# A change to a kernel

A Trainium2 kernel in raw Bass. Each change is traced through the code before it is run; then its result is given, and at the end why.

## The inputs

The reference program's inputs, by name, type and shape:

~~~text
L0_attn_x: float32 [32, 512, 256]
L0_attn_dn_g: float32 [256]
L0_attn_dn_b: float32 [256]
L0_attn_gates_w: float32 [256, 768]
L0_attn_gates_b: float32 [768]
L0_attn_lr_w: float32 [256, 1]
L0_attn_lr_b: float32 [1]
L0_attn_out_w: float32 [256, 256]
L0_attn_out_b: float32 [256]
L0_attn_mn_g: float32 [256]
L0_attn_mn_b: float32 [256]
L0_attn_w1: float32 [256, 256]
L0_attn_b1: float32 [256]
L0_attn_w2: float32 [256, 256]
L0_attn_b2: float32 [256]
L0_ffn_w_gate: int32 [768, 256]
L0_ffn_w_up: int32 [768, 256]
L0_ffn_w_down: int32 [256, 768]
~~~

## The kernel

This version passes the check below. Parts that the changes do not touch are left out, as marked.

~~~python
from contextlib import ExitStack
import concourse.bass as bass
from concourse import mybir
ALU = mybir.AluOpType
ACT = mybir.ActivationFunctionType
F32 = mybir.dt.float32
F32R = mybir.dt.float32r
I32 = mybir.dt.int32
P = 128
EPS = 1e-5
QUANT = 1.0 / 127.0
SUB = 32
A0, A1, A2, S0, FG, FU, FO0, FO1 = range(8)
def wait(eng, sem, value):
    if isinstance(value, int) and value <= 0:
        return
    eng.wait_ge(sem, value)
def delta_block_kernel(nc, x, dn_g, dn_b, gates_w, gates_b, lr_w, lr_b, out_w, out_b, mn_g, mn_b,
                       w1, b1, w2, b2, w_gate, w_up, w_down, out):
    NS, T, C = x.shape
    H = w_gate.shape[0]
    TB, CB, HB = T // P, C // P, H // P
# ... lines 23 to 27 left out
    NSUB = T // SUB
# ... lines 29 to 32 left out
    xhT_d = nc.dram_tensor("xhT_scratch", [NS, P, 2 * CB * T], F32, kind="Internal").ap()
# ... lines 34 to 46 left out
    with ExitStack() as ctx:
        def sb(name, shape, dt=F32, c=ctx):
            return c.enter_context(nc.sbuf_tensor(name, shape, dt))
        held = []
        def sem(name):
            held.append(nc.alloc_semaphore(name=name))
            return held[-1]
# ... lines 54 to 59 left out
        ps = ctx.enter_context(nc.psum_tensor("ps", [P, 8, 512], F32))
# ... lines 61 to 80 left out
        xhT = sb("xhT", [P, 2, CB, T], F32R)
# ... lines 82 to 89 left out
        late = sb("late", [P, 6, T])
# ... lines 91 to 109 left out
        def split_matmul(pe, dst, a2, a_at, b2, b_at, start, stop, before=None, **kw):
# ... lines 111 to 122 left out
        def invert_step(eng, lanes, m, q):
# ... lines 124 to 130 left out
                eng.reciprocal(inv_diag, low[:, 0:SUB * SUB:SUB + 1]).then_inc(dinv, 1)
                return
            if q == 1:
                eng.wait_ge(dinv, m + 1)
                eng.tensor_tensor(low3, low3, inv_diag.unsqueeze(2).broadcast_to([P, SUB, SUB]), ALU.mult).then_inc(scaled_, 1)
                return
            j, half = (q - 2) // 2, q % 2
            n, w = SUB - 1 - j, j + 1
            t3 = tmp[:, 0:n * w].rearrange("p (r c) -> p r c", c=w)
            if half == 0:
                if j == 0:
                    eng.wait_ge(scaled_, m + 1)
                wait(eng, subd, m * (SUB - 1) + j)
                eng.tensor_tensor(t3, low3[:, j + 1:SUB, j:j + 1].broadcast_to([P, n, w]),
                                  inv3[:, j:j + 1, 0:w].broadcast_to([P, n, w]), ALU.mult).then_inc(prod, 1)
            else:
                eng.wait_ge(prod, m * (SUB - 1) + j + 1)
                eng.tensor_tensor(inv3[:, j + 1:SUB, 0:w], inv3[:, j + 1:SUB, 0:w], t3,
                                  ALU.subtract).then_inc(subd, 1)
        def invert_flip(eng, lanes, m, done):
            low, inv, subd = lanes[0], lanes[1], lanes[-1]
            eng.wait_ge(subd, (SUB - 1) * (m + 1))
            eng.tensor_copy(low[:, :].rearrange("p (r c) -> p r c", c=SUB),
                            inv[:, :].rearrange("p (r c) -> p c r", c=SUB)).then_inc(done, 1)
        def lane_sems(tag):
            return tuple(sem(what + tag) for what in ("low_in", "inv_zero", "dinv", "low_scaled", "prod", "subd"))
        def load_diag(sp, n, done):
            diag = bass.AP(tensor=gg_d.tensor, offset=gg_d[n].offset + OFF, ap=[[GW + 1, P], [P, TB], [1, 1]])
            with nc.allow_non_contiguous_dma(reason="one diagonal"):
                sp.dma_start(dg[:, :].unsqueeze(2), diag).then_inc(done, 16)
        def key_scales(pool, n, loaded_, n_loaded, made, count):
            ri, r = rho[:, n % 2, 0, :], rho[:, n % 2, 1, :]
            s_, b_, l_ = (rs[:, n % 2, q, :] for q in range(3))
            pool.wait_ge(loaded_, n_loaded)
            pool.tensor_tensor(ri, dg[:, :], mhalf4[:, :], ALU.pow).then_inc(made[0], 1)
            pool.wait_ge(made[0], count)
            pool.tensor_tensor(r, dg[:, :], ri, ALU.mult).then_inc(made[1], 1)
            pool.tensor_tensor(l_, scal[:, n, S_LR, :], ri, ALU.mult)
            pool.wait_ge(made[1], count)
            pool.tensor_tensor(s_, scal[:, n, S_S, :], r, ALU.mult)
            pool.tensor_tensor(b_, scal[:, n, S_B, :], r, ALU.mult).then_inc(made[2], 1)
        def keep_busy(pe, bank, count):
            for _ in range(count):
                pe.matmul(ps[:, bank, 0:P], ones[:, :], ones[:, :], start=True, stop=True)
        gates_v = gates_w.rearrange("(k p) o -> p k o", p=P)
        def col(v):
            return v.rearrange("(k p) -> p k", p=P)
        def row(v):
            return v.rearrange("(a c) -> a c", a=1)
        dcol = sb("dcol", [P, 2, CB])
        with ExitStack() as pre:
            KW = C + 2
            wall = sb("wallk", [P, CB, KW], c=pre)
            brow = sb("browk", [1, 2], c=pre)
            diff = sb("diff", [P, CB], c=pre)
            diff_bc = sb("diff_bc", [P, CB, P], c=pre)
            wg = sb("wgk", [P, CB, C], c=pre)
            kcol = sb("kcol", [P, CB], c=pre)
            kbias = sb("kbias", [P, 2, CB], c=pre)
            spare = sb("spare", [P, TB], c=pre)
            lrow = sb("lrow", [P, 2], c=pre)
            wlr = sb("wlr", [P, CB, 2], c=pre)
            wkT = sb("wkT", [P, CB, C], c=pre)
# ... lines 194 to 199 stand in the diff
            wg_done, kcol_ps, kcol_done = sem("wg_done"), sem("kcol_ps"), sem("kcol_done")
            kbias_done = sem("kbias_done")
            lrow_ps, lrow_done, wlr_done = sem("lrow_ps"), sem("lrow_done"), sem("wlr_done")
            wkT_ps, wkT_ev, s_ps, s_hi, s_lo = sem("wkT_ps"), sem("wkT_ev"), sem("s_ps"), sem("s_hi"), sem("s_lo")
            lr_hi, lr_lo = sem("lr_hi"), sem("lr_lo")
            id_done, x32_zero = sem("id_done"), sem("x32_zero")
            T0, P0, G0 = 0, 2, 4
            def setup_sp(sp):
                load_x(sp, 0)
                with nc.allow_non_contiguous_dma(reason="a few columns, once"):
                    sp.dma_start(wall[:, :, 0:C], gates_v[:, :, C:2 * C]).then_inc(loaded, 16)
                    sp.dma_start(dcol[:, 0, :], col(dn_g)).then_inc(loaded, 16)
                    sp.dma_start(dcol[:, 1, :], col(dn_b)).then_inc(loaded, 16)
                    sp.dma_start(kbias[:, 0, :], col(gates_b)[:, CB:2 * CB]).then_inc(loaded, 16)
                    sp.wait_ge(pads, 2)
                    sp.dma_start(wall[:, :, C:C + 1], lr_w.rearrange("(k p) o -> p k o", p=P)).then_inc(loaded, 16)
                    sp.dma_start(brow[:, 0:1], row(lr_b)).then_inc(loaded, 16)
            def setup_pool(pool):
                pool.memset(wall[:, :, C:KW], 0.0).then_inc(pads, 1)
                pool.memset(brow[:, :], 0.0).then_inc(pads, 1)
                pool.memset(ones[:, :], 1.0).then_inc(ones_set, 1)
                pool.wait_ge(ones_set, 1)
                pool.affine_select(out=ident[:, :], in_=ones[:, :], compare_op=ALU.is_equal, fill=0.0,
                                   base=0, pattern=[[-1, P]], channel_multiplier=1).then_inc(id_done, 1)
                pool.memset(upper[:, :], 0.0).then_inc(zeroed, 1)
                pool.wait_ge(zeroed, 1)
                for a in range(QPB - 1):
                    pool.memset(upper[a * SUB:(a + 1) * SUB, (a + 1) * SUB:P], -1.0).then_inc(minus, 1)
                pool.wait_ge(minus, QPB - 1)
                pool.memset(eps4[:, :], EPS)
                pool.memset(mhalf4[:, :], -0.5)
                pool.memset(zero4[:, :], 0.0)
                pool.memset(one4[:, :], 1.0)
                pool.memset(x32[:, :, :], 0.0).then_inc(x32_zero, 1)
                pool.memset(xT32[:, :, :], 0.0).then_inc(x32_zero, 1)
                pool.wait_ge(x32_zero, 2)
                pool.wait_ge(id_done, 1)
            def setup_dve(dve):
                dve.wait_ge(ones_set, 1)
                dve.wait_ge(loaded, 6 * 16)
                dve.tensor_tensor(diff[:, :], dcol[:, 1, :], dcol[:, 0, :], ALU.subtract).then_inc(diff_done, 1)
                dve.wait_ge(diff_done, 1)
                for k in range(CB):
                    dve.tensor_scalar(diff_bc[:, k, :], ones[:, :], diff[:, k:k + 1], None,
                                      ALU.mult).then_inc(diff_bc_done, 1)
                for k in range(CB):
                    dve.tensor_scalar(wg[:, k, :], wall[:, k, 0:C], dcol[:, 0, k:k + 1], None, ALU.mult).then_inc(wg_done, 1)
                dve.tensor_scalar(kbias[:, 1, :], kbias[:, 0, :], 1.0 / C, None, ALU.mult).then_inc(kbias_done, 1)
            def setup_kcol(dve):
                dve.wait_ge(kbias_done, 1)
                dve.wait_ge(kcol_ps, 1)
                dve.scalar_tensor_tensor(out=kcol[:, :], in0=ps[:, P0, 0:CB], scalar=1.0 / C, in1=kbias[:, 1, :],
                                         op0=ALU.mult, op1=ALU.add).then_inc(kcol_done, 1)
            def setup_lr(dve):
                dve.wait_ge(lrow_ps, 1)
                dve.tensor_scalar(lrow[:, :], ps[:, P0 + 1, 0:2], 1.0 / C, None, ALU.mult).then_inc(lrow_done, 1)
                dve.wait_ge(lrow_done, 1)
                for k in range(CB):
                    dve.scalar_tensor_tensor(out=wlr[:, k, :], in0=wall[:, k, C:KW], scalar=dcol[:, 0, k:k + 1],
# ... lines 259 to 264 stand in the diff
                    dve.tensor_tensor(pT2[q][1][:, :, 0:2], wlr[:, :, :], pT2[q][0][:, :, 0:2].bitcast(F32),
                                      ALU.subtract).then_inc(lr_lo, 1)
            def s_bank():
                return ps[:, G0 + 1, :].rearrange("p (k c) -> p k c", c=C)
            def setup_s(dve):
                dve.wait_ge(s_hi, 1)
                dve.tensor_tensor(s2[1][:, :, :], s_bank(), s2[0][:, :, :].bitcast(F32), ALU.subtract).then_inc(s_lo, 1)
            def setup_act(act):
                act.wait_ge(ones_set, 1)
                act.activation(spare[:, :], ones[:, 0:TB], ACT.Identity)
                act.wait_ge(wkT_ps, 1)
                act.wait_ge(kcol_done, 1)
                for o in range(CB):
                    act.activation(wkT[:, o, :], ps[:, G0, o * C:(o + 1) * C], ACT.Identity, scale=1.0,
                                   bias=kcol[:, o:o + 1]).then_inc(wkT_ev, 1)
            def act_s(act):
                act.wait_ge(s_ps, 1)
                act.activation(s2[0][:, :, :], s_bank(), ACT.Copy).then_inc(s_hi, 1)
            def setup_pe(pe):
                pe.wait_ge(ones_set, 1)
                keep_busy(pe, G0 + 3, 14)
                pe.wait_ge(loaded, 6 * 16)
                pe.wait_ge(ones_set, 1)
                pe.wait_ge(diff_done, 1)
                for o in range(CB):
                    for k in range(CB):
                        mm = pe.matmul(ps[:, P0, o:o + 1], wall[:, k, o * P:(o + 1) * P], diff[:, k:k + 1],
                                       start=(k == 0), stop=(k == CB - 1))
                mm.then_inc(kcol_ps, 1)
                pe.wait_ge(id_done, 1)
                pe.wait_ge(wg_done, CB)
                for o in range(CB):
                    for k in range(CB):
                        mm = pe.transpose(ps[:, G0, o * C + k * P:o * C + (k + 1) * P], wg[:, k, o * P:(o + 1) * P], ident[:, :])
                mm.then_inc(wkT_ps, 1)
                keep_busy(pe, G0 + 3, 6)
                pe.wait_ge(diff_bc_done, CB)
                for k in range(CB):
                    pe.matmul(ps[:, P0 + 1, 0:2], diff_bc[:, k, :], wall[:, k, C:KW], start=(k == 0), stop=False)
                pe.matmul(ps[:, P0 + 1, 0:2], ones[0:1, :], brow[:, :], start=False, stop=True).then_inc(lrow_ps, 1)
                pe.wait_ge(wkT_ev, CB)
                for m in range(CB):
                    for o in range(CB):
                        mm = pe.matmul(ps[:, G0 + 1, m * C:(m + 1) * C], wkT[:, o, m * P:(m + 1) * P], wkT[:, o, :],
                                       start=(o == 0), stop=(o == CB - 1))
                mm.then_inc(s_ps, 1)
            xk = sb("xk", [P, 3, TB, C], c=pre)
            bst = sb("bst", [P, 2, TB, 6], c=pre)
            mv = sb("mv", [P, 2, TB, 2], c=pre)
# ... lines 314 to 319 stand in the diff
            lstep, ln_rest = sems("lstep", 6), sem("ln_rest")
            xhT_ps, xhT_hi, xhT_lo = sems("xhT_ps", CB), sems("xhT_hi", CB), sems("xhT_lo", CB)
            pT_ps, pT_hi, pT_lo = sems("pT_ps", CB), sems("pT_hi", CB), sems("pT_lo", CB)
            g_ps, g_act, g_dve = sem("g_ps"), sem("g_act"), sem("g_dve")
            def load_x(sp, n):
                sp.dma_start(xk[:, n % 3, :, :], x_v[n]).then_inc(x_in[n % 3], 16)
            def store_xhT(sp, n):
                for k in range(CB):
                    sp.wait_ge(xhT_lo[k], n + 1)
                sp.dma_start(xhT_d[n], xhTk[n % 3][:, :, :, :].bitcast(F32).rearrange("p h k t -> p (h k t)")).then_inc(xhT_out[n % 3], 16)
            def store_gram(sp, n):
                if n < NS - 1:
                    sp.wait_ge(g_act, n + 1)
                    sp.wait_ge(g_dve, n + 1)
                for a in range(QPB):
                    sp.dma_start(low_v[n][a], ggk[n % 2][a * SUB:(a + 1) * SUB, OFF:GW].rearrange("p (j c) -> p j c", c=P)
                                 [:, :, a * SUB:(a + 1) * SUB]).then_inc(low_out[n % 2], 16)
                sp.dma_start(gg_d[n], ggk[n % 2]).then_inc(gg_out[n % 2], 16)
            def keys_sp(sp):
                for n in range(1, 3):
                    load_x(sp, n)
                sp.wait_ge(xh_done, 1)
                load_x(sp, 3)
                store_xhT(sp, 0)
                for n in range(NS):
                    if n >= 2:
                        store_gram(sp, n - 2)
                    if n + 4 < NS:
                        sp.wait_ge(xh_done, n + 2)
                        load_x(sp, n + 4)
                    if n + 1 < NS:
                        store_xhT(sp, n + 1)
                    if n < INTS_FIRST:
                        load_weights(sp, n)
                    elif n < INTS_FIRST + INTS:
                        load_ints(sp, n - INTS_FIRST)
                    if n == GROUP + 2:
                        load_low(sp)
                    if n == INV_LAST + 1:
                        store_inv(sp)
                    if n == INV_LAST + 2:
                        load_first(sp)
            def stats(dve, n):
                dve.wait_ge(x_in[n % 3], 16 * (n // 3 + 1))
                wait(dve, ln_rest, n - 1)
                for j in range(TB):
                    bn = dve.bn_stats(bst[:, 0, j, :], xk[:, n % 3, j, :])
                bn.then_inc(bn_done, 1)
                dve.wait_ge(bn_done, n + 1)
                dve.tensor_copy(bst[:, 1, :, :], bst[:, 0, :, :]).then_inc(bn_copied, 1)
                dve.wait_ge(bn_copied, n + 1)
                for j in range(TB):
                    agg = dve.bn_aggr(mv[:, n % 2, j, :], bst[:, 1, j, :])
                agg.then_inc(mv_done, 1)
            def dve_xhT(dve, n):
                for k in range(CB):
                    dve.wait_ge(xhT_hi[k], n + 1)
                    dve.tensor_tensor(xhTk2[n % 3][1][:, k, :], ps[:, T0 + k, :], xhTk2[n % 3][0][:, k, :].bitcast(F32),
                                      ALU.subtract).then_inc(xhT_lo[k], 1)
            def dve_pT(dve, n):
                for k in range(CB):
                    dve.wait_ge(pT_hi[k], n + 1)
                    dve.tensor_tensor(pT2[n % 2][1][:, k, 2:2 + T], ps[:, P0 + k, :], pT2[n % 2][0][:, k, 2:2 + T].bitcast(F32),
                                      ALU.subtract).then_inc(pT_lo[k], 1)
            grams = ps[:, G0:G0 + TB, :]
            def blocks(n):
                return ggk[n % 2].rearrange("p (j c) -> p j c", c=P)
            def stored(eng, n):
                wait(eng, gg_out[n % 2], 16 * (n // 2))
                wait(eng, low_out[n % 2], 16 * QPB * (n // 2))
            def act_g(act, n):
                act.wait_ge(g_ps, n + 1)
                stored(act, n)
                act.activation(ggk[n % 2][:, P:P + 2 * C].rearrange("p (j c) -> p j c", c=C), grams[:, 2:4, 2:2 + C], ACT.Copy)
                act.activation(blocks(n)[:, LOWER + 2, :], grams[:, 2, 2 + C:2 + C + P], ACT.Copy)
                act.activation(scal[:, n, S_LR, 2:4].unsqueeze(2), grams[:, 2:4, 0:1], ACT.Copy).then_inc(g_act, 1)
            def dve_g(dve, n):
                dve.wait_ge(g_ps, n + 1)
                stored(dve, n)
                dve.tensor_copy(blocks(n)[:, 0:LOWER + 2:LOWER + 1, :], grams[:, 1, 2:2 + C].rearrange("p (j c) -> p j c", c=P))
                dve.tensor_copy(blocks(n)[:, LOWER - 1:LOWER + 4:4, :],
                                grams[:, 0, 2 + P:2 + P + C].rearrange("p (j c) -> p j c", c=P))
                dve.tensor_copy(blocks(n)[:, LOWER, :], grams[:, 0, 2:2 + P])
                dve.tensor_copy(scal[:, n, S_LR, 0:2].unsqueeze(2), grams[:, 0:2, 0:1]).then_inc(g_dve, 1)
            def keys_dve(dve):
                stats(dve, 0)
                setup_dve(dve)
# ... lines 407 to 415 stand in the diff
                    dve_pT(dve, n)
                    if n + 1 < NS:
                        dve_xhT(dve, n + 1)
                    if n + 3 < NS:
                        stats(dve, n + 3)
                    prep_dve(dve, n - PREP)
                    if n == INV_FIRST - 1:
                        for q in range(2):
                            invert_step(dve, lanes0, 0, q)
                dve_g(dve, NS - 2)
                dve_g(dve, NS - 1)
            def act_xhT(act, n):
                wait(act, xhT_out[n % 3], 16 * (n // 3))
# ... lines 429 to 438 stand in the diff
                    wait(act, xhT_ps[k], n)
                for j in range(TB):
                    op = act.activation(xh[:, j, :], xk[:, n % 3, j, :], ACT.Identity,
                                        scale=scal[:, n, S_S, j:j + 1], bias=scal[:, n, S_B, j:j + 1])
                op.then_inc(xh_done, 1)
            def keys_act(act):
                make_xh(act, 0)
                act_s(act)
                act_xhT(act, 0)
                make_xh(act, 1)
                for n in range(NS):
                    if n >= 2:
                        act_g(act, n - 2)
                    act_pT(act, n)
                    if n + 1 < NS:
                        act_xhT(act, n + 1)
                    if n + 2 < NS:
                        make_xh(act, n + 2)
                    prep_act(act, n - PREP)
                act_g(act, NS - 2)
                act_g(act, NS - 1)
            def norms(pool, n):
                m, v = mv[:, n % 2, :, 0], mv[:, n % 2, :, 1]
                L = [lns[:, q, :] for q in range(4)]
                s_, b_, r1, sh = (scal[:, n, q, :] for q in (S_S, S_B, S_R1, S_SH))
                pool.wait_ge(mv_done, n + 1)
                pool.tensor_scalar(L[0], v, 1.0 + EPS, EPS * EPS, ALU.mult, ALU.add).then_inc(lstep[0], 1)
                pool.wait_ge(lstep[0], n + 1)
                pool.tensor_tensor(s_, L[0], mhalf4[:, :], ALU.pow).then_inc(lstep[1], 1)
                pool.wait_ge(lstep[1], n + 1)
                pool.tensor_tensor(L[1], s_, m, ALU.mult).then_inc(lstep[2], 1)
                pool.wait_ge(lstep[2], n + 1)
                pool.tensor_scalar(b_, L[1], -1.0, 1.0, ALU.mult, ALU.add).then_inc(ln_done, 1)
                pool.tensor_scalar(L[2], v, EPS, None, ALU.add).then_inc(lstep[3], 1)
                pool.wait_ge(lstep[3], n + 1)
                pool.tensor_tensor(r1, L[2], mhalf4[:, :], ALU.pow).then_inc(lstep[4], 1)
                pool.wait_ge(lstep[4], n + 1)
                pool.tensor_tensor(L[3], m, r1, ALU.mult).then_inc(lstep[5], 1)
                pool.wait_ge(lstep[5], n + 1)
                pool.tensor_scalar(sh, L[3], -1.0, None, ALU.mult).then_inc(ln_rest, 1)
            def keys_pool(pool):
                for n in range(3):
                    norms(pool, n)
                for n in range(NS):
                    if n + 3 < NS:
                        norms(pool, n + 3)
                    prep_pool(pool, n - PREP)
                    if n == INV_FIRST - 2:
                        invert_start(pool, lanes0, 0)
                    for q in range(2 + INV_EACH * (n - INV_FIRST), 2 + INV_EACH * (n - INV_FIRST + 1)):
                        if 2 <= q < INV_STEPS:
                            invert_step(pool, lanes0, 0, q)
                        elif q == INV_STEPS:
                            invert_flip(pool, lanes0, 0, flipped0)
                key_scales(pool, 0, first_in, 16 * FIRST, first_rho, 1)
            def pe_xhT(pe, n):
# ... lines 495 to 506 stand in the diff
                                 xhTk2[n % 3], [(slice(None), k, slice(None)) for k in range(CB)], True, True,
                                 before=None if m else lambda k: pe.wait_ge(xhT_lo[k], n + 1)).then_inc(pT_ps[m], 1)
            def pe_gram(pe, n):
                wait(pe, g_act, n)
                wait(pe, g_dve, n)
                def row(j, bank, at, c0, w, before=None):
                    return split_matmul(pe, ps[:, G0 + bank, at:at + w],
                                        xhTk2[n % 3], [(slice(None), k, slice(j * P, (j + 1) * P)) for k in range(CB)],
                                        pT2[n % 2], [(slice(None), k, slice(c0, c0 + w)) for k in range(CB)], True, True,
                                        before=before)
# ... lines 517 to 523 stand in the diff
                pe.wait_ge(s_lo, 1)
                for n in range(NS):
                    pe_pT(pe, n)
                    if n + 1 < NS:
# ... lines 528 to 533 stand in the diff
                pe_gram(pe, NS - 1)
                keep_busy(pe, P0, 5)
            lanes0 = (sb("low0", [P, SUB * SUB], c=pre), sb("inv0", [P, SUB * SUB], c=pre),
                      sb("tmp0", [P, SUB // 2 * SUB // 2], c=pre)) + lane_sems("_first")
            inv_out, first_in, first_rho = sem("inv_out_first"), sem("first_in"), sems("first_rho", 3)
            FIRST = 2 * QPB + 4
            INV_FIRST, INV_EACH = GROUP + 4, 4
            INV_LAST = INV_FIRST + (INV_STEPS - 2) // INV_EACH
            flipped0 = sem("flipped_first")
            assert INV_LAST + 2 < NS
            QV = 2 * C
            wqv = sb("wqv", [P, CB, QV], c=pre)
            bqv = sb("bqv", [P, 2, QV // P], c=pre)
            qcol = sb("qcol", [P, QV // P], c=pre)
            mcol = sb("mcol", [P, 3, CB], c=pre)
            wo = sb("wo", [P, CB, C], c=pre)
            w1raw = sb("w1raw", [P, CB, C], c=pre)
            borow = sb("borow", [P, C], c=pre)
            wscaled = sb("wscaled", [P, CB, QV], c=pre)
            wvT = sb("wvT", [P, CB, C], c=pre)
            wqT = sb("wqT", [P, CB, C], c=pre)
            wvo = sb("wvo", [P, CB, C], c=pre)
            wqk = sb("wqk", [P, CB, C], c=pre)
            w1f = sb("w1f", [P, CB, C], c=pre)
            w2f = sb("w2f", [P, CB, C], c=pre)
            b1w = sb("b1w", [P, CB], c=pre)
            w_loaded, ints_in, ints_f = sem("w_loaded"), sem("ints_in"), sem("ints_f")
            scaled = sem("scaled")
            w_shift_ps, w_shift_done, bqv_done = sem("w_shift_ps"), sem("w_shift_done"), sem("bqv_done")
            tq_ps, tq_done, vo_ps, vo_done = sem("tq_ps"), sem("tq_done"), sem("vo_ps"), sem("vo_done")
            qk_ps, qk_done = sem("qk_ps"), sem("qk_done")
            b1_ps, b1_sb, b1_done, w1_done, bo_done = sem("b1_ps"), sem("b1_sb"), sem("b1_done"), sem("w1_done"), sem("bo_done")
            w_split_hi, w_split_done = sem("w_split_hi"), sem("w_split_done")
            LOADS = 11
            whole = ((w2f, w22, None, 0), (w1f, w12, w1_done, CB), (wqk, wqk2, qk_done, 1), (wvo, wvo2, vo_done, 1))
            PREP = 8
            SPLIT_AT = 6
            def piece(q):
                return ps[:, T0 + 1, q * P:(q + 1) * P]
            pieces = ps[:, T0 + 1, :].rearrange("p (q c) -> p q c", c=P)
            def four(t):
                return t.rearrange("p (q c) -> p q c", c=P)
            def load_low(sp):
                lows_stored(sp, GROUP)
                sp.dma_start(lanes0[0][:, :], low_slot[0]).then_inc(lanes0[3], 16)
            def store_inv(sp):
                sp.wait_ge(flipped0, 1)
                sp.dma_start(inv_slot[0], lanes0[1][:, :]).then_inc(inv_out, 16)
                sp.dma_start(invT_slot[0], lanes0[0][:, :]).then_inc(inv_out, 16)
            def load_weights(sp, part):
                small = (
                    (wqv[:, :, 0:C], gates_v[:, :, 0:C]), (wqv[:, :, C:QV], gates_v[:, :, 2 * C:3 * C]),
                    (bqv[:, 0, 0:CB], col(gates_b)[:, 0:CB]), (bqv[:, 0, CB:2 * CB], col(gates_b)[:, 2 * CB:3 * CB]),
                    (mcol[:, 0, :], col(mn_g)), (mcol[:, 1, :], col(mn_b)), (mcol[:, 2, :], col(b1)),
                    (wo[:, :, :], out_w.rearrange("(k p) o -> p k o", p=P)),
                    (w1raw[:, :, :], w1.rearrange("(k p) o -> p k o", p=P)),
                    (w2f[:, :, :], w2.rearrange("(k p) o -> p k o", p=P)),
                    (borow[:, :], row(out_b).partition_broadcast(P)),
                )
                assert len(small) == LOADS
                with nc.allow_non_contiguous_dma(reason="a few columns, once"):
                    for dst, src in small[2 * part:2 * part + 2]:
                        sp.dma_start(dst, src).then_inc(w_loaded, 16)
                if part == 5:
                    sp.dma_start(b2_bc[:, :], row(b2).partition_broadcast(P)).then_inc(ints_in, 16)
# ... lines 599 to 619 left out
            def finish_sp(sp):
                for q in range(3):
                    sp.wait_ge(xhT_out[q], 16 * ((NS + 2 - q) // 3))
                sp.wait_ge(w_loaded, LOADS * 16)
                sp.wait_ge(ints_in, 16 * (INTS + 1))
                sp.wait_ge(first_in, 16 * FIRST)
                store_gram(sp, NS - 2)
            def prep_dve(dve, q):
                if q == 0:
                    dve.wait_ge(bqv_done, 1)
                    dve.wait_ge(w_shift_ps, 1)
                    dve.scalar_tensor_tensor(out=qcol[:, :], in0=ps[:, T0 + 1, 0:QV // P], scalar=1.0 / C, in1=bqv[:, 1, :],
                                             op0=ALU.mult, op1=ALU.add).then_inc(w_shift_done, 1)
                floats = INTS_FIRST + INTS + 1 - PREP
                if floats <= q < floats + 3:
                    dst, src = ((wgf, wgi), (wuf, wui), (wdf, wdi))[q - floats]
                    dve.wait_ge(ints_in, 16 * (INTS + 1))
                    dve.tensor_copy(dst[:, :, :], src[:, :, :]).then_inc(ints_f, 1)
                if SPLIT_AT < q <= SPLIT_AT + len(whole):
                    n = q - SPLIT_AT - 1
                    w, (hi, lo), _, _ = whole[n]
                    dve.wait_ge(w_split_hi, n + 1)
                    dve.tensor_tensor(lo[:, :, :], w[:, :, :], hi[:, :, :].bitcast(F32), ALU.subtract).then_inc(w_split_done, 1)
            def prep_pool(pool, q):
                if q == 2:
                    pool.wait_ge(b1_sb, 1)
                    pool.tensor_tensor(b1f[:, :], b1w[:, :], mcol[:, 2, :], ALU.add).then_inc(b1_done, 1)
            def prep_act(act, q):
                if q == -1:
                    act.wait_ge(w_loaded, LOADS * 16)
                    for k in range(CB):
                        act.activation(wscaled[:, k, :], wqv[:, k, :], ACT.Identity, scale=dcol[:, 0, k:k + 1],
                                       bias=zero4[:, 0:1]).then_inc(scaled, 1)
                if q == 0:
                    act.activation(bqv[:, 1, :], bqv[:, 0, :], ACT.Copy, scale=1.0 / C).then_inc(bqv_done, 1)
                    act.activation(bo_bc[:, :], borow[:, :], ACT.Copy, scale=1.0 / C).then_inc(bo_done, 1)
                if q == 1:
                    for k in range(CB):
                        act.activation(w1f[:, k, :], w1raw[:, k, :], ACT.Identity, scale=mcol[:, 0, k:k + 1],
                                       bias=zero4[:, 0:1]).then_inc(w1_done, 1)
                    act.wait_ge(b1_ps, 1)
                    act.activation(b1w[:, :], piece(0)[:, 0:CB], ACT.Copy).then_inc(b1_sb, 1)
                if q in (2, 3):
                    act.wait_ge(w_shift_done, 1)
                    act.wait_ge(tq_ps, q - 1)
                    for o in range(CB):
                        op = act.activation((wqT, wvT)[q - 2][:, o, :], ps[:, T0 + 1, o * C:(o + 1) * C], ACT.Identity, scale=1.0,
                                            bias=qcol[:, CB * (q - 2) + o:CB * (q - 2) + o + 1])
                    op.then_inc(tq_done, 1)
                if q == 4:
                    act.wait_ge(vo_ps, 1)
                    act.activation(four(wvo[:, :, :].rearrange("p a b -> p (a b)")), pieces, ACT.Copy).then_inc(vo_done, 1)
                if q == 5:
                    act.wait_ge(qk_ps, 1)
                    act.activation(four(wqk[:, :, :].rearrange("p a b -> p (a b)")), pieces, ACT.Copy).then_inc(qk_done, 1)
                if SPLIT_AT <= q < SPLIT_AT + len(whole):
                    w, (hi, lo), made, n = whole[q - SPLIT_AT]
                    if made is not None:
                        act.wait_ge(made, n)
                    act.activation(hi[:, :, :], w[:, :, :], ACT.Copy).then_inc(w_split_hi, 1)
            def prep_evicted(pe, q):
                if 0 <= q < SPLIT_AT:
                    done, count = ((w_shift_done, 1), (b1_sb, 1), (tq_done, 1), (tq_done, 2), (vo_done, 1), (qk_done, 1))[q]
                    pe.wait_ge(done, count)
# ... lines 684 to 689 stand in the diff
                        for k in range(CB):
                            mm = pe.matmul(ps[:, T0 + 1, b:b + 1], wqv[:, k, b * P:(b + 1) * P], diff[:, k:k + 1],
                                           start=(k == 0), stop=(k == CB - 1))
                    mm.then_inc(w_shift_ps, 1)
                if q == 1:
                    for m in range(CB):
                        for k in range(CB):
                            mm = pe.matmul(piece(0)[:, m:m + 1], w1raw[:, k, m * P:(m + 1) * P], mcol[:, 1, k:k + 1],
                                           start=(k == 0), stop=(k == CB - 1))
                    mm.then_inc(b1_ps, 1)
                if q in (2, 3):
                    pe.wait_ge(scaled, CB)
                    for m in range(CB):
                        for k in range(CB):
                            c0 = (q - 2) * C + m * P
                            mm = pe.transpose(piece(CB * m + k), wscaled[:, k, c0:c0 + P], ident[:, :])
                    mm.then_inc(tq_ps, 1)
                if q == 4:
                    pe.wait_ge(tq_done, 2)
                    for m in range(CB):
                        for h in range(2):
                            for k in range(CB):
                                mm = pe.matmul(piece(2 * m + h), wvT[:, k, m * P:(m + 1) * P], wo[:, k, h * P:(h + 1) * P],
                                               start=(k == 0), stop=(k == CB - 1))
                    mm.then_inc(vo_ps, 1)
                if q == 5:
                    for m in range(CB):
                        for h in range(2):
                            for k in range(CB):
                                mm = pe.matmul(piece(2 * m + h), wkT[:, k, m * P:(m + 1) * P], wqT[:, k, h * P:(h + 1) * P],
                                               start=(k == 0), stop=(k == CB - 1))
                    mm.then_inc(qk_ps, 1)
            with nc.Block() as block:
                @block.sync
                def _(sp):
                    setup_sp(sp)
                    keys_sp(sp)
                    finish_sp(sp)
                @block.gpsimd
                def _(pool):
                    setup_pool(pool)
                    keys_pool(pool)
                    pool.wait_ge(b1_done, 1)
                @block.vector
                def _(dve):
                    keys_dve(dve)
                    dve.wait_ge(w_split_done, len(whole))
                    dve.wait_ge(ints_f, 3)
                @block.scalar
                def _(act):
                    setup_act(act)
                    keys_act(act)
                    act.wait_ge(bo_done, 1)
                @block.tensor
                def _(pe):
                    setup_pe(pe)
                    keys_pe(pe)
            end_program()
        with ExitStack() as mc:
            def mb(name, shape, dt=F32):
                return sb(name, shape, dt, c=mc)
            p1 = mb("p1", [P, TB, P])
            x64 = mb("x64", [P, TB, P])
            HALF = P // 2
# ... lines 754 to 765 left out
            xh2T2 = pair("xh2T", [P, CB, T], c=mc)
            h12 = pair("h1", [P, CB, T], c=mc)
            xa = mb("xa", [P, TB, C])
            xh3T2 = pair("xh3T", [P, CB, T], c=mc)
            x3h, x3l = xh3T2
            h1 = hf
            hh = mb("hh", [P, HB, T], F32R)
            hl = mb("hl", [P, HB, T], F32R)
# ... lines 774 to 809 left out
            def after(eng, sem, n, each=1):
                wait(eng, sem, min(n, NS) * each)
# ... lines 812 to 821 left out
            with nc.Block() as block:
# ... lines 823 to 909 left out
                def pe_weights(pe, i, f):
                    if i > 0:
                        return
                    wait(pe, wt_ev, f + 1 - len(FREE))
# ... lines 914 to 933 left out
                def pe_body(pe, i, att, mlp, down, m, r):
# ... lines 935 to 939 left out
                    if att:
                        wait(pe, inv_in, i * 32 * QPB)
                        wait(pe, gg_in, i * 16)
# ... lines 943 to 1040 left out
                    if att:
                        pe.wait_ge(m2_ev, i + 1)
                        wait(pe, xhT_in, 16 * i)
# ... lines 1044 to 1060 left out
                def act_hh(act, i, h):
                    act.wait_ge(hf_ev[h], i)
                    act.activation(hh[:, h, :], hf[:, h % 2, :], ACT.Copy).then_inc(hh_ev[h], 1)
                def act_z(act, i, j):
                    act.wait_ge(z_ps[j], i + 1)
                    act.activation(z2[0][:, j, :], ps[:, A1, 0:C], ACT.Copy).then_inc(z_hi[j], 1)
                def act_hi(act, dst, banks, src, done, n):
                    for k in range(CB):
                        act.wait_ge(src[k], n)
                        act.activation(dst[:, k, :], ps[:, banks[k], :], ACT.Copy).then_inc(done[k], 1)
# ... lines 1071 to 1076 left out
                def act_weights(act, i, steps):
                    for f in steps if i == 0 else ():
                        dst = (wgT, wuT, wdT)[f // 3][:, :, :].rearrange("p a b -> p (a b)")
                        act.wait_ge(wt_ps, f + 1)
                        act.activation(dst[:, f % 3 * 4 * P:(f % 3 + 1) * 4 * P], ps[:, FREE[f % len(FREE)], :],
                                       ACT.Copy).then_inc(wt_ev, 1)
                def act_body(act, i, att, mlp, down, m, r):
# ... lines 1084 to 1095 left out
                    if att:
                        wait(act, inv_in, i * 32 * QPB)
                        after(act, z_ps[0], i)
                        act.activation(x64[:, :, REST:P], x32[:, :, REST:P], ACT.Copy).then_inc(xd_tail, 1)
                    if mlp:
                        act_hi(act, xh2T2[0], (FO0, FO1), t2_ps, t2_hi, i)
                    if att:
                        wait(act, xin, i * 16)
                        wait(act, rho_made[2], i)
# ... lines 1105 to 1133 left out
                    if att:
                        act.wait_ge(bt_ps, i + 1)
                        act.activation(flat(bt2[0]), ps[:, A2, :], ACT.Copy).then_inc(bt_hi, 1)
# ... lines 1137 to 1146 left out
                    if att:
                        act.wait_ge(e_ps, i + 1)
                        act.activation(flat(e2[0]), ps[:, A0, :], ACT.Copy).then_inc(e_hi, 1)
# ... lines 1150 to 1153 left out
                    if att:
                        act.wait_ge(m2_sum, i + 1)
                        act.activation(m22[0][:, :, :], m2[:, :, :], ACT.Copy).then_inc(m2_hi, 1)
# ... lines 1157 to 1248 left out
                def dve_body(dve, i, att, mlp, down, m, r):
# ... lines 1250 to 1253 left out
                    if att:
                        wait(dve, gg_in, i * 16)
# ... lines 1256 to 1333 left out
                    if att:
                        wait(dve, xin, i * 16)
# ... lines 1336 to 1362 left out
                def pool_body(pool, i, att, mlp, down, m, r):
# ... lines 1364 to 1377 left out
                    if r == 0:
                        wait(pool, inv_out, 32 * m)
# ... lines 1380 to 1400 left out
                    if att:
                        wait(pool, xin, i * 16)
# ... lines 1403 to 1422 left out
                def load_blocks(sp, n):
                    sp.wait_ge(pT_ps, n)
                    wait(sp, inv_out, 32 * (n // GROUP))
# ... lines 1426 to 1492 left out
~~~

## The check

Each version is built for the chip and then run in the instruction-level simulator with its race detector on. The run must end, and the outputs must be finite and agree with the reference within bounds. A version can fail by a data race, a semaphore race, a deadlock, NaN or inf, wrong values, a read of memory that it has not written, or a refusal by the build. The simulator fills memory that was never written with NaN and refuses most reads of bytes that still belong to an earlier tile.

## Change 1, to the kernel above

~~~diff
--- before.py
+++ after.py
@@ -194,6 +194,7 @@
             s2 = pair("s", [P, CB, C], c=pre)
             pT = [sb(f"pT{q}", [P, 2, CB, 2 + T], F32R, c=pre) for q in range(2)]
             pT2 = [(t[:, 0, :, :], t[:, 1, :, :]) for t in pT]
+            pT0 = [sb(f"pT0{q}", [P, CB, 2 + P], c=pre) for q in range(2)]
             pads, loaded = sem("pads"), sem("loaded")
             ones_set, zeroed, minus = sem("ones_set"), sem("zeroed"), sem("minus")
             diff_done, diff_bc_done = sem("diff_done"), sem("diff_bc_done")
@@ -259,6 +260,8 @@
                                              in1=lrow[:, :], op0=ALU.mult, op1=ALU.add).then_inc(wlr_done, 1)
                 dve.wait_ge(wlr_done, CB)
                 for q in range(2):
+                    dve.tensor_copy(pT0[q][:, :, 0:2], wlr[:, :, :]).then_inc(lr0_done, 1)
+                for q in range(2):
                     dve.tensor_copy(pT2[q][0][:, :, 0:2], wlr[:, :, :]).then_inc(lr_hi, 1)
                 dve.wait_ge(lr_hi, 2)
                 for q in range(2):
@@ -314,6 +317,8 @@
             lns = sb("lns", [P, 4, TB], c=pre)
             xhTk = [sb(f"xhTk{q}", [P, 2, CB, T], F32R, c=pre) for q in range(3)]
             xhTk2 = [(t[:, 0, :, :], t[:, 1, :, :]) for t in xhTk]
+            xhT0 = [sb(f"xhT0{q}", [P, CB, P], c=pre) for q in range(3)]
+            xhT0_done, pT0_done, lr0_done = sem("xhT0_done"), sem("pT0_done"), sem("lr0_done")
             x_in, xhT_out = sems("x_in", 3), sems("xhT_out", 3)
             bn_done, bn_copied = sem("bn_done"), sem("bn_copied")
             mv_done, ln_done, xh_done = sem("mv_done"), sem("ln_done"), sem("xh_done")
@@ -407,9 +412,9 @@
                 setup_kcol(dve)
                 stats(dve, 1)
                 setup_lr(dve)
-                stats(dve, 2)
                 setup_s(dve)
                 dve_xhT(dve, 0)
+                stats(dve, 2)
                 for n in range(NS):
                     if n >= 2:
                         dve_g(dve, n - 2)
@@ -429,10 +434,12 @@
                 for k in range(CB):
                     act.wait_ge(xhT_ps[k], n + 1)
                     act.activation(xhTk2[n % 3][0][:, k, :], ps[:, T0 + k, :], ACT.Copy).then_inc(xhT_hi[k], 1)
+                act.activation(xhT0[n % 3][:, :, :], ps[:, T0:T0 + CB, 0:P], ACT.Copy).then_inc(xhT0_done, 1)
             def act_pT(act, n):
                 for k in range(CB):
                     act.wait_ge(pT_ps[k], n + 1)
                     act.activation(pT2[n % 2][0][:, k, 2:2 + T], ps[:, P0 + k, :], ACT.Copy).then_inc(pT_hi[k], 1)
+                act.activation(pT0[n % 2][:, :, 2:2 + P], ps[:, P0:P0 + CB, 0:P], ACT.Copy).then_inc(pT0_done, 1)
             def make_xh(act, n):
                 act.wait_ge(ln_done, n + 1)
                 for k in range(CB):
@@ -495,12 +502,14 @@
                 pe.wait_ge(xh_done, n + 1)
                 for k in range(CB):
                     wait(pe, xhT_lo[k], n)
+                wait(pe, xhT0_done, n)
                 prep_evicted(pe, n - 2 - PREP)
                 for k in range(CB):
                     for j in range(TB):
                         mm = pe.transpose(ps[:, T0 + k, j * P:(j + 1) * P], xh[:, j, k * P:(k + 1) * P], ident[:, :])
                     mm.then_inc(xhT_ps[k], 1)
             def pe_pT(pe, n):
+                wait(pe, pT0_done, n)
                 for m in range(CB):
                     wait(pe, pT_lo[m], n)
                     split_matmul(pe, ps[:, P0 + m, :], s2, [(slice(None), k, slice(m * P, (m + 1) * P)) for k in range(CB)],
@@ -517,7 +526,10 @@
                 row(3, 3, 0, 0, 2 + C, lambda k: pe.wait_ge(pT_lo[k], n + 1))
                 row(2, 2, 0, 0, 2 + C + P)
                 row(1, 1, 0, 0, 2 + C)
-                row(0, 0, 0, 0, 2 + P)
+                pe.wait_ge(xhT0_done, n + 1)
+                pe.wait_ge(pT0_done, n + 1)
+                for k in range(CB):
+                    pe.matmul(ps[:, G0, 0:2 + P], xhT0[n % 3][:, k, :], pT0[n % 2][:, k, :], start=(k == 0), stop=(k == CB - 1))
                 row(3, 0, 2 + P, 2 + C, C).then_inc(g_ps, 1)
             def keys_pe(pe):
                 pe_xhT(pe, 0)
@@ -528,6 +540,7 @@
                         pe_xhT(pe, n + 1)
                     if n == 1:
                         pe.wait_ge(lr_lo, 2)
+                        pe.wait_ge(lr0_done, 2)
                     if n >= 1:
                         pe_gram(pe, n - 1)
                     prep_pe(pe, n - PREP)
@@ -684,6 +697,7 @@
             def prep_pe(pe, q):
                 if 0 <= q < SPLIT_AT:
                     pe.wait_ge(xhT_lo[1], q + PREP + 2)
+                    pe.wait_ge(xhT0_done, q + PREP + 2)
                 if q == 0:
                     pe.wait_ge(w_loaded, LOADS * 16)
                     for b in range(4):
~~~

### Trace

1. The diff, in order.
- `pT0`: two F32 tensors [P, CB, 2+P].
- `setup_lr`: two DVE copies of `wlr` into `pT0[q][:, :, 0:2]`, each incrementing `lr0_done`.
- `xhT0`: three F32 tensors [P, CB, P], with semaphores `xhT0_done`, `pT0_done`, `lr0_done`.
- `keys_dve`: `stats(dve, 2)` moves behind `setup_s` and `dve_xhT(dve, 0)`.
- `act_xhT`: one more ACT read, of banks T0 and T0+1 (0, 1), columns 0:128, into `xhT0[n % 3]`.
- `act_pT`: one more ACT read, of banks P0 and P0+1 (2, 3), into `pT0[n % 2]`.
- `pe_xhT`, `pe_pT`: waits on the previous count.
- `pe_gram`: row 0, bank G0 (4), becomes two plain fp32 matmuls.
- `keys_pe` and `prep_pe`: waits on `lr0_done` and `xhT0_done`.

2. Shapes. `s_bank()` views one 512-wide bank as CB by C, and C = CB·128, so CB = 2, C = 256. `grams` spans TB banks from G0 = 4 and T fills a bank, so T = 512, TB = 4. The `xhT0` copy is [128, 2, 128] to the same shape. The `pT0` copy is also [128, 2, 128], into columns 2:130. ACT may read PSUM and write SBUF, and several banks in one read are allowed. The new matmul has a 128 by 128 stationary operand and 130 moving columns, both F32, into 130 fp32 columns of one bank. All legal. The growth is 3·1024 + 2·1040 = 5152 bytes per partition; the total cannot be formed because allocations are left out.

3. Are all bytes of `pT0` written before the first gram? Columns 2:130 come from `act_pT(n)`, and `pe.wait_ge(pT0_done, n + 1)` precedes the matmuls. Columns 0:2 come from the DVE copies, behind `dve.wait_ge(wlr_done, CB)`. The first gram runs in PE trip n = 1, after `pe.wait_ge(lr0_done, 2)`. Both slots receive those columns once and ACT never overwrites them. `xhT0[0]` is covered by `pe.wait_ge(xhT0_done, n + 1)`. The reads are covered.

4. Can ACT overwrite an operand that a gram still reads? `act_pT(n)` reuses the slot of gram n-2. PE trip n-1 issues gram n-2 before trip n issues `pe_pT(n)`, and ACT waits `pT_ps[k] >= n + 1`. The Trainium skill states that matmuls complete in program order, so gram n-2 has finished. With n = 2: gram 0 is in trip 1, pT 2 in trip 2. `act_xhT(n)` reuses the slot of gram n-3, in PE trip n-2; `pe_xhT(n)` is in trip n-1, later. Both reuses are ordered.

5. Does the moved `stats(dve, 2)` close a cycle? DVE now waits for `s_hi` and `xhT_hi` first. ACT gives them after `make_xh(0)`, which needs `ln_done >= 1`, from `norms(0)`, from `mv_done >= 1`, from `stats(0)`. PE gives `s_ps` from setup and `xhT_ps` after `xh_done >= 1`. Nothing there needs `mv_done` 3. Pool's `norms(2)` merely waits longer. `load_x(5)` reuses slot 2 only behind `xh_done >= 3`, which itself needs `stats(2)`. The `mv` slot is guarded by `wait(dve, ln_rest, 1)`. No cycle and no new overwrite.

6. Do the new PE waits close a cycle? In trip n, PE needs `pT0_done >= n`, `xhT0_done >= n + 1` and, for gram n-1, counts of n. ACT trip n-1 has done `act_pT(n-1)` and `act_xhT(n)`. In trip 0 the needs are 0 and 1, and ACT's prologue supplies the 1. In middle trip 8, `prep_pe` q = 0 needs `xhT0_done >= 10`; ACT trip 8 supplies it through `act_xhT(9)`, fed by `pe_xhT(9)` already issued. For q = 5 the need is 15, the same trip offset as `xhT_lo[1]`. Last: gram NS-1 needs NS of each, and ACT emits both NS times. Each semaphore has one incrementing engine with monotone waits. These waits close.

7. Can PE overwrite banks while ACT makes the extra copy? T banks: `wait(pe, xhT0_done, n)` precedes the next transposes, and the prep wait covers bank T0+1. P banks: `wait(pe, pT0_done, n)` precedes `pe_pT(n)`. The trailing `keep_busy(pe, P0, 5)` comes after the last gram's `pT0_done` wait. Writes against the new reads are ordered.

8. Row 0 start flags: k = 0 starts and k = 1 accumulates in bank 4. Row 3's second block then starts in the same bank at column 130. Its start clears only bits, and row 0 has finished accumulating. `g_ps` sits on the last matmul. Columns 0:2 of `pT0` hold full `wlr`, equal to the hi plus lo parts used before. Values remain correct.

9. What separates the new ACT reads from DVE's reads of the same banks? Take n = 0. ACT issues hi[0] on bank 0 (`xhT_hi[0]` = 1), hi[1] on bank 1 (`xhT_hi[1]` = 1), then `act.activation(xhT0[n % 3][:, :, :], ps[:, T0:T0 + CB, 0:P], ACT.Copy)` over banks 0 and 1. DVE does `dve.wait_ge(xhT_hi[k], n + 1)` and reads `ps[:, T0 + k, :]`. The old order gave ACT bank k first and DVE bank k afterwards, with ACT moved on to bank k+1. The new ACT instruction returns to both banks with no wait on `xhT_lo`, and DVE waits on nothing from `xhT0_done`. The completion of hi[1] releases both the DVE read of bank 1 and the ACT read of banks 0 and 1. They touch the same bank on all 128 partitions, unordered.

10. Is read against read harmless? As data it is: no byte changes. But the PSUM page of the Trainium skill says ScalarE and VectorE reading one bank and quadrant together raise a collision, read pairs included, and colliding readers can get wrong data. DVE's 512-column subtraction is long, and ACT starts right behind the same release, so overlap is likely every trip. `act_pT` against `dve_pT` on banks 2 and 3 has the same form. `act_g` and `dve_g`, by contrast, split cleanly: banks 6, 7 and banks 4, 5.

11. Weighing. Initialisation, slot reuse, PE overwrites, counts and values close. The one open fault is the unordered ACT/DVE pair on banks 0 and 1, first met at `act_xhT(0)` with `dve_xhT(0)`, then on banks 2 and 3. The remaining doubt is whether the check counts two reads of one bank as a bank conflict. The forecast is a PSUM bank conflict reported as a data race.

Verdict before the run: it fails with a data race (chance of passing: 42 in 100).

### Result

The version failed with a data race.

~~~text
PsumBankConflict: PSUM bank conflict (core 0): DVE READ(ps) and the earlier Activation READ(ps) both use PSUM bank 0, partitions 0-31, and nothing orders them: the earlier instruction is Activation instruction #11 and engine DVE is only synchronized with Activation instructions through #9.
Prior Instruction I-2092 : ACT Activation out=[dt.float32@xhT00_set:[[256, 128], [1, 256]]] in=[dt.float32@ps_set:[[4096, 128], [512, 2], [1, 128]], 0, 1, 0] func=ActivationFunctionType.Copy  update:S[xhT0_done]++1
Current Instruction I-1184 : DVE TensorTensor wait:S[xhT_hi0]>=1 out=[dt.float32r@xhTk0_set+1024:[[2048, 128], [1, 512]]] in=[dt.float32@ps_set:[[4096, 128], [1, 512]], dt.float32@xhTk0_set:[[2048, 128], [1, 512]]] op=AluOpType.subtract  update:S[xhT_lo0]++1
~~~

## Trying a fix

Step 9 found it: I-2092, Activation #11, is `act_xhT(0)`'s added copy; I-1184 is `dve_xhT(0)` at k = 0, and `xhT_hi0` >= 1 covers only #9. DVE must wait for `xhT0_done`, and in `dve_pT` for `pT0_done`, leaving ACT free of DVE.

~~~diff
--- before.py
+++ after.py
@@ -378,4 +378,5 @@
                 agg.then_inc(mv_done, 1)
             def dve_xhT(dve, n):
+                dve.wait_ge(xhT0_done, n + 1)
                 for k in range(CB):
                     dve.wait_ge(xhT_hi[k], n + 1)
@@ -383,4 +384,5 @@
                                       ALU.subtract).then_inc(xhT_lo[k], 1)
             def dve_pT(dve, n):
+                dve.wait_ge(pT0_done, n + 1)
                 for k in range(CB):
                     dve.wait_ge(pT_hi[k], n + 1)
~~~

Each DVE subtraction now follows ACT's last read of its banks, and PE already waits for both engines before rewriting them. ACT emits its copy straight after the hi copies with no wait between, and neither ACT nor PE needs this step's subtraction of the first bank to reach the second, so no cycle arises. Both semaphores count one per step from ACT alone, so n + 1 fits. No space is added. A second fault hidden in the fp32 row or left-out code is the main remaining risk. Chance of passing: 88 in 100.

The patched version passed the check.

The run confirms that the two added waits clear the reported conflict and bring no deadlock or wrong value in the check; the patched version was not run on a chip. The patch cures the fault, and the change stays whole. It gives up the overlap of DVE's subtraction on the first bank with ACT's copy of the second. The wait in `dve_pT`, on banks 2 and 3, was not tested alone.

## Why change 1 failed

Two engines may not use one PSUM bank and quadrant at once, reads included: the check enforces this, and the PSUM page of the Trainium skill states it. Before the change, `xhT_hi[k]` and `pT_hi[k]` each followed the only read of their bank in `act_xhT(n)` and `act_pT(n)`. A chip is at risk: the skill measured the read pair raising `PSUM_COLLISION` with mostly wrong data. Whether these two overlap there was not run.

The trace in hindsight. The forecast was right, and step 9 decided it.

Step 9 has false words: "The completion of hi[1] releases both the DVE read of bank 1 and the ACT read of banks 0 and 1". The ACT read carries no wait and is merely next in ACT's queue. The reported DVE read, of bank 0, is released by `xhT_hi[0]`. Step 10's "ACT starts right behind the same release" repeats the error.

Step 10's "overlap is likely every trip" is a guess about timing. The result settles step 11's doubt: the check does report two reads of one bank. Step 6's "monotone waits" does not hold for PE on `xhT0_done`: in trip n, `pe_xhT(n + 1)` waits for n + 1 and `pe_gram(n - 1)` then waits for n. This is harmless, because the count never falls. The conclusions of steps 3 to 8 agree with the pass of the patched version, which keeps the change's slots, PE waits and fp32 row. Step 2 left the space total open on left-out lines; both versions were built and run.

To carry over. When an access to a PSUM bank is added on one engine, check that every access by another engine to the same bank and quadrant is ordered before or after it, even if both accesses are reads. A semaphore incremented by an earlier access does not cover the added one.
